# A change to a kernel

A Trainium2 kernel in raw Bass. Each change is traced through the code before it is run; then its result is given, and at the end why.

## The kernel

This version passes the check below. Parts that the changes do not touch are left out, as marked.

~~~python
from contextlib import ExitStack
import concourse.bass as bass
from concourse import mybir
F32 = mybir.dt.float32
F16 = mybir.dt.float16
ALU = mybir.AluOpType
ACT = mybir.ActivationFunctionType
AX = mybir.AxisListType
P = 128
BANK = 512
NEG = 1.0e10
LN_EPS = 1e-5
DEG_EPS = 1e-8
H_SCALE = 1024.0
T_SCALE = 0.5
LN2_15 = 10.397207708399179
NODE_HEADS = 4
def build(nc, x_in, adj, w_node, b_node, k_heads, wq, bq, wk, wv, bv, t_in, w2, w3, b3, out):
    N, D = x_in.shape
    NB = -(-N // P)
    LAST = N - (NB - 1) * P
    DT = D // P
    CHUNKS = [(c, min(BANK, N - c)) for c in range(0, N, BANK)]
    BPC = BANK // P
    NCH = len(CHUNKS)
    PIECES = [(0, P), (P, BANK - P)] + CHUNKS[1:]
    S_UNIT = H_SCALE * T_SCALE * float(D) ** 0.5
    L0_TURN_Y, L0_FIN, L0_HT = 2, 3, 5
    LOADS = [(0, 5), (5, NB - 1), (NB - 1, NB)]
    RING = 6
    assert NCH == 3 and DT == 2 and LAST > 64
    def rows(b):
        return LAST if b == NB - 1 else P
    def cols(b):
        return slice(b * P, b * P + rows(b))
    ctx = ExitStack()
    with ctx:
        def sb(name, shape, dt=F32):
            return ctx.enter_context(nc.sbuf_tensor(name, shape, dt))
        def sem(name):
            return ctx.enter_context(nc.semaphore(name))
        x = sb("x", [P, NB, D])
        h_parts = sb("h_parts", [P, 2, NB, 2, D], F16)
        adj_rows = sb("adj_rows", [P, 3, N])
        adj_scaled = sb("adj_scaled", [P, 2, N])
        adj16 = sb("adj16", [P, 2, N], F16)
        adjT = sb("adjT", [P, NB, N], F16)
        p_hi = sb("p_hi", [P, 2, N], F16)
        p_lo = sb("p_lo", [P, 2, N], F16)
        pT = sb("pT", [P, 2, 2 * NB * P], F16)
# ... lines 51 to 63 left out
        hT32 = sb("hT32", [P, DT, N])
        hT = sb("hT", [P, 2, DT, N], F16)
        t32 = sb("t32", [P, DT, BANK])
        tT = sb("tT", [P, 2, DT, N], F16)
# ... lines 68 to 74 left out
        mb_qk = sb("mb_qk", [P, DT])
# ... lines 76 to 82 left out
        one_minus_t = sb("one_minus_t", [P, 1])
# ... lines 84 to 97 left out
        deg = sb("deg", [P, NB])
        deg_eps = sb("deg_eps", [P, NB])
        dis = sb("dis", [P, NB])
        ps = ctx.enter_context(nc.psum_tensor("ps", [P, 8, BANK], F32))
        ps_flat = ps[:, :, :].rearrange("p a b -> p (a b)")
        ps16 = ps_flat.bitcast(F16)
        S_AT, T_AT = 0, 3 * BANK
        ps_adjT = ps16[:, 0:NB * P]
        ps_pT = ps16[:, 2 * T_AT:2 * T_AT + 2 * NB * P]
        ps_y = ps[:, 6, 0:D]
        ps_scores = ps_flat[:, S_AT:S_AT + N]
        ps_yT = ps[:, 7, 0:DT * P].rearrange("p (d r) -> p d r", d=DT)
        ps_big = ps_flat[:, 0:6 * BANK].rearrange("p (d n) -> p d n", d=DT)
# ... lines 111 to 124 left out
        ps_cleared = sem("ps_cleared")
# ... lines 126 to 136 left out
        lo_ready = sem("lo_ready")
        x_added = sem("x_added")
# ... lines 139 to 141 left out
        exp_ready = sem("exp_ready")
        exp32_ready = sem("exp32_ready")
        plo_ready = sem("plo_ready")
        adj16_ready = sem("adj16_ready")
        adj_scaled_ready = sem("adj_scaled_ready")
        deg_ready = sem("deg_ready")
        dege_ready = sem("dege_ready")
        dis_ready = sem("dis_ready")
        rden_ready = sem("rden_ready")
        p_turned = sem("p_turned")
        pT_ready = sem("pT_ready")
        adj_turned = sem("adj_turned")
        adjT_ready = sem("adjT_ready")
        y_mm = sem("y_mm")
# ... lines 156 to 159 left out
        head_ready = sem("head_ready")
        hT_mm = sem("hT_mm")
        hT32_ready = sem("hT32_ready")
        hThi_ready = sem("hThi_ready")
        hTlo_ready = sem("hTlo_ready")
        t_mm = sem("t_mm")
        t32_ready = sem("t32_ready")
        tThi_ready = sem("tThi_ready")
        tTlo_ready = sem("tTlo_ready")
        scores_mm = sem("scores_mm")
        logits_ready = max_ready
# ... lines 171 to 175 left out
        def adj_landed(eng, m):
            eng.wait_ge(adj_loaded[m % 3], 16 * (m // 3 + 1))
# ... lines 178 to 187 left out
        def _(sp):
# ... lines 189 to 207 left out
            for i, (a, z) in enumerate(LOADS[:-1]):
                sp.dma_start(x[:, a:z, :], x_in[a * P:z * P, :].rearrange("(b p) d -> p b d", p=P)
                             ).then_inc(x_loaded[i], 16)
            sp.dma_start(x[0:LAST, NB - 1, :], dram_rows(x_in, NB - 1)).then_inc(x_loaded[2], 16)
            for m in range(2 * NB):
                b = m % NB
                if m >= 3:
                    old = m - 3
                    if old < NB:
                        sp.wait_ge(exp_ready, old + 1)
                        sp.wait_ge(adj16_ready, old + 1)
                    else:
                        sp.wait_ge(adj_scaled_ready, old - NB + 1)
                        sp.wait_ge(deg_ready, old - NB + 1)
                sp.dma_start(adj_rows[0:rows(b), m % 3, :], dram_rows(adj, b)).then_inc(adj_loaded[m % 3], 16)
                if m == 1:
                    load_weights_early()
# ... lines 225 to 231 left out
        def _(pool):
# ... lines 233 to 242 left out
            def ln_scale(n):
# ... lines 244 to 253 left out
                g.tensor_tensor(rstd3[0:r, b:b + 1], var_eps[0:r, n:n + 1], minus_half[0:r, 0:1],
                                ALU.pow).then_inc(rstd3_ready, 1)
                pool.wait_ge(rstd3_ready, b + 1)
                pool.wait_ge(dis_ready, b + 1)
                g.tensor_tensor(rstd[0:r, n:n + 1], rstd3[0:r, b:b + 1], dis[0:r, b:b + 1],
                                ALU.mult).then_inc(rstd_ready, 1)
            def cast_adj(b):
                adj_landed(pool, b)
                if b >= 2:
                    pool.wait_ge(adj_turned, b - 1)
                g.tensor_scalar(adj16[0:rows(b), b % 2, :], adj_rows[0:rows(b), b % 3, :], 1.0, 1.0,
                                ALU.mult, ALU.mult).then_inc(adj16_ready, 1)
            def split_hT(b):
                pool.wait_ge(hT32_ready, b + 1)
                g.tensor_scalar(hT[:, 0, :, cols(b)], hT32[:, :, cols(b)], 1.0, 1.0,
                                ALU.mult, ALU.mult).then_inc(hThi_ready, 1)
                pool.wait_ge(hThi_ready, b + 1)
                g.tensor_tensor(hT[:, 1, :, cols(b)], hT32[:, :, cols(b)], hT[:, 0, :, cols(b)],
                                ALU.subtract).then_inc(hTlo_ready, 1)
            def split_t(c):
                a, w = CHUNKS[c]
                pool.wait_ge(t32_ready, 2 * c + 2)
                g.tensor_scalar(tT[:, 0, :, a:a + w], t32[:, :, 0:w], 1.0, 1.0,
                                ALU.mult, ALU.mult).then_inc(tThi_ready, 1)
                pool.wait_ge(tThi_ready, c + 1)
                g.tensor_tensor(tT[:, 1, :, a:a + w], t32[:, :, 0:w], tT[:, 0, :, a:a + w],
                                ALU.subtract).then_inc(tTlo_ready, 1)
            def prepare_weights():
                pool.wait_ge(w_loaded["k"], 16)
                g.tensor_tensor(k_sum, kh_raw[:, 0], kh_raw[:, 1], ALU.add).then_inc(ksum_ready, 1)
                g.tensor_tensor(kh_raw[:, 2], kh_raw[:, 2], kh_raw[:, 3], ALU.add).then_inc(ksum_ready, 1)
                pool.wait_ge(ksum_ready, 2)
                g.tensor_tensor(k_sum, k_sum, kh_raw[:, 2], ALU.add).then_inc(ksum_ready, 1)
                pool.wait_ge(ksum_ready, 3)
                g.tensor_scalar(k_sum, k_sum, 1.0 / NODE_HEADS, 1.0 / H_SCALE, ALU.mult, ALU.mult
                                ).then_inc(ksum_ready, 1)
                pool.wait_ge(w_loaded["bnode"], 16 * DT)
                for e in range(DT):
                    g.tensor_scalar(bnode_wide[:, e, :], ones[:, :], bnode[:, e:e + 1], H_SCALE,
                                    ALU.mult, ALU.mult).then_inc(bwide_ready, 1)
                pool.wait_ge(w_loaded["t"], 16)
                g.tensor_scalar(one_minus_t[:, :], ts[:, :], -1.0, 1.0, ALU.mult, ALU.add).then_inc(omt_ready, 1)
            for k, (a, z) in enumerate(LOADS):
                r = rows(a)
                pool.wait_ge(mv_ready, z)
                g.tensor_scalar(minus_mean[0:r, a:z], mean_var[0:r, a:z, 0], -1.0, 1.0, ALU.mult, ALU.mult
                                ).then_inc(mmean_ready, 1)
                g.tensor_scalar(var_eps[0:r, a:z], mean_var[0:r, a:z, 1], H_SCALE ** -2, LN_EPS * H_SCALE ** -2,
                                ALU.mult, ALU.add).then_inc(ve0_ready, 1)
                pool.wait_ge(ve0_ready, k + 1)
                g.tensor_tensor(rstd[0:r, a:z], var_eps[0:r, a:z], minus_half[0:r, 0:z - a], ALU.pow
                                ).then_inc(rstd0_ready, 1)
            cast_adj(0)
            cast_adj(1)
            prepare_weights()
            for s in range(NB + L0_HT + 1):
                if 0 <= s - L0_FIN < NB:
                    ln_scale(NB + s - L0_FIN)
                if 1 <= s and s + 1 < NB:
                    cast_adj(s + 1)
                b = s - L0_HT
                if 0 <= b < NB:
                    split_hT(b)
                    if b % BPC == BPC - 1 or b == NB - 1:
                        split_t(b // BPC)
            def scale_adj(b):
                adj_landed(pool, NB + b)
                if b >= 2:
                    pool.wait_ge(logits_ready, NB + b - 1)
                g.tensor_scalar(adj_scaled[0:rows(b), b % 2, :], adj_rows[0:rows(b), (NB + b) % 3, :],
                                2.0, S_UNIT, ALU.mult, ALU.mult).then_inc(adj_scaled_ready, 1)
            def add_bias(layer, b, bias):
                r = rows(b)
                wait_centred(pool, layer * NB + b)
# ... lines 328 to 352 left out
        def _(act):
            s_ = nc.scalar
            def ln_hi(n):
                layer, b = divmod(n, NB)
                r = rows(b)
                wait_centred(act, n)
                if layer:
                    act.wait_ge(rstd_ready, n - NB + 1)
                else:
                    act.wait_ge(rstd0_ready, load_of(b) + 1)
                if layer >= 2:
                    act.wait_ge(y_mm, NB * (layer - 1))
                s_.activation(h_parts[0:r, layer % 2, b, 0, :], centred[0:r, n % RING, :], ACT.Copy,
                              scale=rstd[0:r, n:n + 1]).then_inc(hi_ready, 1)
            def exp0(b):
                r = rows(b)
                act.wait_ge(shift_ready, b + 1)
                adj_landed(act, b)
                if b >= 2:
                    act.wait_ge(p_turned, b - 1)
                s_.activation(p_hi[0:r, b % 2, :], adj_rows[0:r, b % 3, :], ACT.Exp, bias=shift[0:r, b:b + 1],
                              scale=NEG, accum_out=den[0:r, b:b + 1]).then_inc(exp_ready, 1)
            def out_adjT(b):
                act.wait_ge(adj_turned, b + 1)
                s_.activation(adjT[:, :, cols(b)],
                              ps_adjT.rearrange("p (j i) -> p j i", j=NB)[:, :, 0:rows(b)], ACT.Copy
                              ).then_inc(adjT_ready, 1)
            def out_y(n):
                r = rows(n % NB)
                act.wait_ge(y_mm, n + 1)
                act.wait_ge(rden_ready, n + 1)
                if n >= 2:
                    act.wait_ge(y_turned, n - 1)
                s_.activation(y_rows[0:r, n % 2, :], ps_y[0:r, :], ACT.Copy, scale=rden[0:r, n:n + 1]
                              ).then_inc(y_ready, 1)
            def out_yT(n):
                r = rows(n % NB)
                act.wait_ge(y_turned, n + 1)
                if n >= 2:
                    act.wait_ge(fin_mm, n - 1)
                s_.activation(yT[:, n % 2, :, 0:r], ps_yT[:, :, 0:r], ACT.Copy).then_inc(yT_ready, 1)
            def out_hT(b):
                act.wait_ge(hT_mm, b + 1)
                s_.activation(hT32[:, :, cols(b)], ps[:, 2, 0:DT * P].rearrange("p (d r) -> p d r", d=DT)[:, :, 0:rows(b)],
                              ACT.Copy).then_inc(hT32_ready, 1)
            def out_t(c):
                a, w = CHUNKS[c]
                for d in range(DT):
                    act.wait_ge(t_mm, DT * c + d + 1)
                    if c:
                        act.wait_ge(tTlo_ready, c)
                    s_.activation(t32[:, d, 0:w], ps[:, (2, 5)[d], 0:w], ACT.Identity, bias=mb_qk[:, d:d + 1],
                                  scale=T_SCALE / H_SCALE).then_inc(t32_ready, 1)
            def out_weight(to, bank, done, count, ready, scale=1.0):
                act.wait_ge(done, count)
                s_.activation(to, ps[:, bank, :].rearrange("p (e f) -> p e f", e=DT), ACT.Copy, scale=scale
                              ).then_inc(ready, 1)
# ... lines 410 to 435 left out
            for b in range(NB):
# ... lines 437 to 439 left out
                if b in (0, 3):
                    exp0(b // 3)
                if b == 6:
                    out_adjT(0)
            for s in range(NB + L0_HT + 1):
                if 0 <= s - L0_TURN_Y < NB:
                    out_y(s - L0_TURN_Y)
                if 0 < s < NB - 1:
                    exp0(s + 1)
                if 0 < s < NB:
                    out_adjT(s)
                out_weights(s)
                if 0 <= s - L0_TURN_Y < NB:
                    out_yT(s - L0_TURN_Y)
                if 0 <= s - L0_FIN < NB:
                    ln_hi(NB + s - L0_FIN)
                b = s - L0_HT
                if 0 <= b < NB:
                    out_hT(b)
                    if b % BPC == BPC - 1 or b == NB - 1:
                        out_t(b // BPC)
            def degree(b):
                r = rows(b)
                adj_landed(act, NB + b)
                if b:
                    act.wait_ge(deg_ready, b)
                s_.activation(adj16[0:r, b % 2, :], adj_rows[0:r, (NB + b) % 3, :], ACT.Copy,
                              accum_out=deg[0:r, b:b + 1]).then_inc(deg_ready, 1)
            def exp1(b):
                r = rows(b)
                n = NB + b
                act.wait_ge(shift_ready, n + 1)
                if b >= 2:
                    act.wait_ge(plo_ready, b - 1)
                s_.activation(p_f32[0:r, b % 2, :], logits[0:r, b % 2, :], ACT.Exp, bias=shift[0:r, n:n + 1],
                              accum_out=den[0:r, n:n + 1]).then_inc(exp32_ready, 1)
                if b >= 2:
                    act.wait_ge(p_turned, n - 1)
                s_.activation(p_hi[0:r, b % 2, :], logits[0:r, b % 2, :], ACT.Exp, bias=shift[0:r, n:n + 1]
                              ).then_inc(exp_ready, 1)
            for s in range(NB + 4):
                if 0 <= s - 3 < NB:
                    out_y(NB + s - 3)
                if 0 <= s - 4 < NB:
                    ln_hi(2 * NB + s - 4)
                if s < NB:
                    degree(s)
                if 0 <= s - 3 < NB:
                    out_yT(NB + s - 3)
                if s < NB:
                    exp1(s)
            act.wait_ge(omt_ready, 1)
            for b in range(NB):
                act.wait_ge(hT_mm, NB + b + 1)
                s_.activation(hT32[:, :, cols(b)], ps_yT[:, :, 0:rows(b)], ACT.Copy, scale=one_minus_t[:, 0:1]
                              ).then_inc(hT32_ready, 1)
            for b in range(NB):
                ln_hi(3 * NB + b)
            act.wait_ge(big_mm, 2)
            for a, w in PIECES:
                s_.activation(yT_all[:, 1, a:a + w], ps_big[:, 1, a:a + w], ACT.Copy).then_inc(big_out_act, 1)
        @block.vector
        def _(dve):
# ... lines 503 to 517 left out
            def ln_centre(n):
                layer, b = divmod(n, NB)
                r = rows(b)
                dve.wait_ge(mv_ready, n + 1)
                if n >= RING:
                    dve.wait_ge(lo_ready, n - RING + 1)
                v.tensor_scalar(centred[0:r, n % RING, :], x[0:r, b, :], mean_var[0:r, n, 0:1], 0.0,
                                ALU.subtract, ALU.max).then_inc(centred_ready, 1)
            def ln_lo(n):
                layer, b = divmod(n, NB)
                r = rows(b)
                dve.wait_ge(hi_ready, n + 1)
                wait_centred(dve, n)
                if layer >= 2:
                    dve.wait_ge(y_mm, NB * (layer - 1))
                v.scalar_tensor_tensor(out=h_parts[0:r, layer % 2, b, 1, :], in0=centred[0:r, n % RING, :],
                                       scalar=rstd[0:r, n:n + 1], in1=h_parts[0:r, layer % 2, b, 0, :],
                                       op0=ALU.mult, op1=ALU.subtract).then_inc(lo_ready, 1)
            def max0(b):
                r = rows(b)
                adj_landed(dve, b)
                v.tensor_reduce(row_max[0:r, b:b + 1], adj_rows[0:r, b % 3, :], AX.X, ALU.max).then_inc(max_ready, 1)
                dve.wait_ge(max_ready, b + 1)
                v.tensor_scalar(shift[0:r, b:b + 1], row_max[0:r, b:b + 1], -NEG, None, ALU.mult
                                ).then_inc(shift_ready, 1)
            def out_pT(n):
                layer, b = divmod(n, NB)
                w = (1 + layer) * NB
                dve.wait_ge(p_turned, n + 1)
                if n >= 2:
                    dve.wait_ge(y_mm, n - 1)
                v.tensor_copy(pT[:, n % 2, 0:w * P].rearrange("p (j i) -> p j i", j=w)[:, :, 0:rows(b)],
                              ps_pT[:, 0:w * P].rearrange("p (j i) -> p j i", j=w)[:, :, 0:rows(b)]
                              ).then_inc(pT_ready, 1)
            def inverse(n):
                r = rows(n % NB)
                dve.wait_ge(exp_ready, n + 1)
                v.reciprocal(rden[0:r, n:n + 1], den[0:r, n:n + 1]).then_inc(rden_ready, 1)
            def add0(b):
                r = rows(b)
                dve.wait_ge(fin_mm, b + 1)
                if b == 0:
                    dve.wait_ge(wprod_ready, 2)
                if b >= 2:
                    dve.wait_ge(x_added, b - 1)
                v.tensor_tensor(head_out[0:r, b % 2, :], ps[0:r, 5, 0:D], bias0[0:r, :], ALU.add
                                ).then_inc(head_ready, 1)
                dve.wait_ge(head_ready, b + 1)
                v.scalar_tensor_tensor(out=x[0:r, b, :], in0=head_out[0:r, b % 2, :], scalar=0.0, in1=x[0:r, b, :],
                                       op0=ALU.max, op1=ALU.add).then_inc(x_added, 1)
# ... lines 568 to 578 left out
            for b in range(NB):
                ln_lo(b)
                if b % 2 == 0 and b + RING - 1 < NB:
                    ln_centre(b + RING - 1)
                if b == 4:
                    out_pT(0)
            inverse(0)
            for s in range(NB + L0_FIN + 1):
                if 0 < s < NB - 1:
                    max0(s + 1)
                if 0 <= s - L0_FIN < NB:
                    add0(s - L0_FIN)
                    ln_stats(NB + s - L0_FIN)
                    ln_centre(NB + s - L0_FIN)
                if 0 < s < NB:
                    inverse(s)
                    out_pT(s)
                if 0 <= s - L0_FIN < NB:
                    ln_lo(NB + s - L0_FIN)
            def logits_max(b):
                r = rows(b)
                n = NB + b
                dve.wait_ge(scores_mm, b + 1)
                dve.wait_ge(adj_scaled_ready, b + 1)
                if b >= 2:
                    dve.wait_ge(exp_ready, n - 1)
                v.tensor_tensor_reduce(logits[0:r, b % 2, :], ps_scores[0:r, :], adj_scaled[0:r, b % 2, :],
                                       1.0 / S_UNIT, -3.0e38, ALU.add, ALU.max, row_max[0:r, n:n + 1]
                                       ).then_inc(max_ready, 1)
                dve.wait_ge(max_ready, n + 1)
                v.tensor_scalar(shift[0:r, n:n + 1], row_max[0:r, n:n + 1], -1.0, LN2_15, ALU.mult, ALU.add
                                ).then_inc(shift_ready, 1)
# ... lines 611 to 618 left out
            def add1(b):
                r = rows(b)
                dve.wait_ge(fin_mm, NB + b + 1)
                dve.wait_ge(xb_ready, b + 1)
                v.tensor_tensor(x[0:r, b, :], ps[0:r, 7, 0:D], x[0:r, b, :], ALU.add).then_inc(x_added, 1)
            dve.wait_ge(t32_ready, DT * NCH)
            v.memset(ps_flat[:, T_AT + (2 * NB - 1) * P // 2:T_AT + NB * P], 0.0).then_inc(ps_cleared, 1)
            for s in range(NB + 4):
                if 0 <= s - 4 < NB:
                    add1(s - 4)
                    ln_stats(2 * NB + s - 4)
                    ln_centre(2 * NB + s - 4)
                if s < NB:
                    logits_max(s)
                if 0 <= s - 4 < NB:
                    ln_lo(2 * NB + s - 4)
                if 0 <= s - 1 < NB:
                    out_pT(NB + s - 1)
# ... lines 637 to 664 left out
        def _(pe):
# ... lines 666 to 680 left out
            def prepare_weights(s):
                if s == 0:
                    turn_weight("w_node", 5)
                if s == 1:
                    pe.wait_ge(wt_ready, 1)
                    pe.wait_ge(ksum_ready, 4)
                    product([ps[:, 5, d * D:(d + 1) * D] for d in range(DT)], tile_of(wn_T), lambda e: k_sum[:, e, :])
                    pe.wait_ge(bwide_ready, DT)
                    product([ps[:, 7, 0:D]], lambda e, m: bnode_wide[:, e, :], lambda e: k_sum[:, e, :])
                if s == 2:
                    turn_weight("wv", 2)
                if s == 3:
                    pe.wait_ge(wt_ready, 2)
                    turn_weight("w3", 2)
                    pe.wait_ge(wt_ready, 3)
                    pe.wait_ge(w_loaded["wq"], 16)
                    pe.wait_ge(w_loaded["wk"], 16)
                    product([ps[:, 2, d * D:(d + 1) * D] for d in range(DT)], tile_of(square["wq"]),
                            lambda e: square["wk"][:, e, :])
                if s == 4:
                    pe.wait_ge(wprod_ready, 3)
                    pe.wait_ge(w_loaded["bq"], 16 * DT)
                    product([ps[:, 2, d:d + 1] for d in range(DT)], tile_of(square["wk"]),
                            lambda e: bq_col[:, e:e + 1])
            def turn(dst, src, b, at):
                r = rows(b)
                for j in range(NB):
                    last = t.transpose(dst[0:rows(j), (at + j) * P:(at + j) * P + r], src[0:r, cols(j)],
                                       ident16[0:r, 0:r])
                return last
            def turn0(b):
                if b:
                    pe.wait_ge(pT_ready, b)
                    pe.wait_ge(adjT_ready, b)
                pe.wait_ge(exp_ready, b + 1)
                turn(ps_pT, p_hi[:, b % 2, :], b, 0).then_inc(p_turned, 1)
                pe.wait_ge(adj16_ready, b + 1)
                turn(ps_adjT, adj16[:, b % 2, :], b, 0).then_inc(adj_turned, 1)
            def weigh(n):
                layer, b = divmod(n, NB)
                r = rows(b)
                pe.wait_ge(pT_ready, n + 1)
                if n:
                    pe.wait_ge(y_ready, n)
                if n == NB:
                    pe.wait_ge(lo_ready, 2 * NB)
                terms = [(0, 0), (0, 1)] + [(1, 0)] * layer
                for j in range(NB):
                    if n == 0:
                        pe.wait_ge(lo_ready, j + 1)
                    for k, (pp, hp) in enumerate(terms):
                        tile = pT[0:rows(j), n % 2, (pp * NB + j) * P:(pp * NB + j) * P + r]
                        last = t.matmul(ps_y[0:r, :], tile, h_parts[0:rows(j), layer % 2, j, hp, :],
                                        start=(j == 0 and k == 0), stop=(j == NB - 1 and k == len(terms) - 1))
                last.then_inc(y_mm, 1)
            def turn_y(n):
                r = rows(n % NB)
                pe.wait_ge(y_ready, n + 1)
                if n >= NB + 1:
                    pe.wait_ge(x_added, n)
                elif n:
                    pe.wait_ge(yT_ready, n)
                else:
                    pe.wait_ge(wprod_ready, 2)
                for d in range(DT):
                    last = t.transpose(ps_yT[:, d, 0:r], y_rows[0:r, n % 2, d * P:(d + 1) * P], ident32[0:r, 0:r])
                last.then_inc(y_turned, 1)
            def final(n, bank, left):
                layer, b = divmod(n, NB)
                r = rows(b)
                for d in range(DT):
                    last = t.matmul(ps[0:r, bank, 0:D], left(d), w_fin[:, layer, d, :],
                                    start=(d == 0), stop=(d == DT - 1))
                last.then_inc(fin_mm, 1)
            def final_att(n, bank):
                pe.wait_ge(yT_ready, n + 1)
                if bank == 5 and n:
                    pe.wait_ge(head_ready, n)
                    if (n - 1 - L0_HT + L0_FIN) >= BPC - 1:
                        pe.wait_ge(t32_ready, DT * ((n - L0_HT + L0_FIN) // BPC))
                final(n, bank, lambda d: yT[:, n % 2, d, 0:rows(n % NB)])
            def turn_h(n, bank):
                layer, b = divmod(n, NB)
                r = rows(b)
                pe.wait_ge(lo_ready, n + 1)
                for d in range(DT):
                    for part in range(2):
                        last = t.matmul(ps[:, bank, d * P:d * P + r],
                                        h_parts[0:r, layer % 2, b, part, d * P:(d + 1) * P],
                                        ident16[0:r, 0:r], start=(part == 0), stop=(part == 1))
                last.then_inc(hT_mm, 1)
            def make_t(c):
                a, w = CHUNKS[c]
                last_block = min((c + 1) * BPC, NB)
                pe.wait_ge(hT32_ready, last_block)
                pe.wait_ge(head_ready, min(last_block + L0_HT - L0_FIN, NB))
                for m, bank in enumerate((2, 5)):
                    for d in range(DT):
                        last = t.matmul(ps[:, bank, 0:w], m_qk[:, d, m * P:(m + 1) * P], hT32[:, d, a:a + w],
                                        start=(d == 0), stop=(d == DT - 1))
                    last.then_inc(t_mm, 1)
            pe.wait_ge(ident_ready, 4)
            pe.wait_ge(ps_cleared, 2)
            for s in range(NB + L0_HT + 1):
                if 0 <= s - L0_FIN < NB:
# ... lines 786 to 790 left out
                    turn_y(s - L0_TURN_Y)
                if 0 <= s - 1 < NB:
                    weigh(s - 1)
                b = s - L0_HT
                if 0 <= b < NB:
                    if b == 0:
                        pe.wait_ge(wprod_ready, 4)
                    else:
                        pe.wait_ge(hT32_ready, b)
                        if b % BPC == 0:
                            pe.wait_ge(t32_ready, 2 * (b // BPC))
                    turn_h(NB + b, 2)
                    if b % BPC == BPC - 1 or b == NB - 1:
                        make_t(b // BPC)
            def scores(b):
                r = rows(b)
                if b:
                    pe.wait_ge(logits_ready, NB + b)
                else:
                    pe.wait_ge(hTlo_ready, NB)
                    pe.wait_ge(adjT_ready, NB)
                    pe.wait_ge(t32_ready, 2 * NCH)
                pe.wait_ge(tTlo_ready, b // BPC + 1)
                for c, (a, w) in enumerate(CHUNKS):
                    terms = [(d, tp, hp) for d in range(DT) for tp, hp in ((0, 0), (0, 1), (1, 0))]
                    for k, (d, tp, hp) in enumerate(terms):
                        last = t.matmul(ps[0:r, c, 0:w], tT[:, tp, d, cols(b)], hT[:, hp, d, a:a + w],
                                        start=(k == 0), stop=(k == len(terms) - 1))
                last.then_inc(scores_mm, 1)
            def turn1(b):
                n = NB + b
                pe.wait_ge(pT_ready, n)
                pe.wait_ge(exp_ready, n + 1)
                if b == 0:
                    pe.wait_ge(ps_cleared, 3)
                turn(ps_pT, p_hi[:, b % 2, :], b, 0)
                pe.wait_ge(plo_ready, b + 1)
                turn(ps_pT, p_lo[:, b % 2, :], b, NB).then_inc(p_turned, 1)
            for s in range(NB + 4):
                if 0 <= s - 4 < NB:
                    final_att(NB + s - 4, 7)
                if s < NB:
                    scores(s)
                if 0 <= s - 1 < NB:
                    turn1(s - 1)
                if 0 <= s - 3 < NB:
                    turn_y(NB + s - 3)
                if 0 <= s - 2 < NB:
                    weigh(NB + s - 2)
            def gather(layer, j, first, last_one, r=P):
                par = layer % 2
                for d in range(DT):
                    for part in range(2):
                        left = h_parts[0:r, par, j, part, d * P:(d + 1) * P]
                        for a, w in CHUNKS:
                            last = t.matmul(ps_big[:, d, a:a + w], left, adjT[0:r, j, a:a + w],
                                            start=(first and part == 0), stop=(last_one and part == 1))
                return last
            pe.wait_ge(x_added, 2 * NB)
            pe.wait_ge(pT_ready, 2 * NB)
            for j in range(NB):
                if j:
                    pe.wait_ge(hT32_ready, NB + j)
                turn_h(2 * NB + j, 7)
                last = gather(2, j, j == 0, j == NB - 1, rows(j))
            last.then_inc(big_mm, 1)
            def final_big(layer, b):
                piece = [k for k, (a, w) in enumerate(PIECES) if a <= b * P < a + w][0]
                pe.wait_ge(big_out, (layer - 2) * len(PIECES) + piece + 1)
                if layer == 3:
                    pe.wait_ge(big_out_act, piece + 1)
                elif b == 0:
                    pe.wait_ge(w2_ready, 1)
                if b >= 2:
                    pe.wait_ge(x_added, layer * NB + b - 1)
                final(layer * NB + b, 6 + b % 2, lambda d: yT_all[:, d, cols(b)])
            nxt = 5
            for b in range(nxt):
                final_big(2, b)
            pe.wait_ge(big_out, len(PIECES))
            for j in range(NB):
                pe.wait_ge(lo_ready, 3 * NB + j + 1)
                last = gather(3, j, j == 0, j == NB - 1, rows(j))
                for b in range(nxt, min(nxt + 2, NB)):
                    final_big(2, b)
                nxt += 2
            last.then_inc(big_mm, 1)
            pe.wait_ge(x_added, 3 * NB)
            for b in range(NB):
                final_big(3, b)
INS = ["x", "adj", "L0_gnn_W_node", "L0_gnn_b_node", "L0_gnn_K", "L1_gnn_Wq", "L1_gnn_bq", "L1_gnn_Wk",
       "L1_gnn_Wv", "L1_gnn_bv", "L2_gnn_t", "L2_gnn_weight", "L3_gnn_W", "L3_gnn_b"]
def kernel(**inputs):
# ... lines 884 to 888 left out
    for name in INS:
        a = np.ascontiguousarray(inputs[name])
        arrays[f"in_{name}"] = a
        args.append(nc.dram_tensor(f"in_{name}", a.shape, mybir.dt.from_np(a.dtype), kind="ExternalInput").ap())
    args.append(nc.dram_tensor("out_x", inputs["x"].shape, F32, kind="ExternalOutput").ap())
# ... lines 894 to 897 left out
~~~

## The check

Each version is built for the chip and then run in the instruction-level simulator with its race detector on. The run must end, and the outputs must be finite and agree with the reference within bounds. A version can fail by a data race, a semaphore race, a deadlock, NaN or inf, wrong values, a read of memory that it has not written, or a refusal by the build. The simulator fills memory that was never written with NaN and refuses most reads of bytes that still belong to an earlier tile. The race detector takes semaphore waits and drains, with what follows from them, as order. Queue order serves between TensorE's matmuls and transposes, except in the row-tile case below; on another engine it does not order a compute instruction's write after an earlier compute instruction's read, whatever the distance. It also counts as data races, when nothing orders them, two engines on one PSUM bank and 32-partition quadrant, reads included; two matmuls from different row tiles of one tiling mode into one bank and quadrant; and two Pool instructions in which different Q7 cores both read or both write the same 16 partitions, the cores being counted from each operand's start partition. A wait on an engine's compute instruction covers its earlier compute instructions. Most reads of SBUF or PSUM bytes last written under another tensor's name are refused, padding included.

## Change 1, to the kernel above

~~~diff
--- before.py
+++ after.py
@@ -26,8 +26,11 @@
     PIECES = [(0, P), (P, BANK - P)] + CHUNKS[1:]
     S_UNIT = H_SCALE * T_SCALE * float(D) ** 0.5
     L0_TURN_Y, L0_FIN, L0_HT = 2, 3, 5
+    T_STEP = [min((c + 1) * BPC, NB) + L0_HT for c in range(NCH - 1)]
+    T_BANKS = [(2, 5)] * (NCH - 1) + [(4, 5)]
     LOADS = [(0, 5), (5, NB - 1), (NB - 1, NB)]
     RING = 6
+    EARLY = [(0, 1), (1, 2), (2, 3)]
     assert NCH == 3 and DT == 2 and LAST > 64
     def rows(b):
         return LAST if b == NB - 1 else P
@@ -102,7 +105,8 @@
         ps_flat = ps[:, :, :].rearrange("p a b -> p (a b)")
         ps16 = ps_flat.bitcast(F16)
         S_AT, T_AT = 0, 3 * BANK
-        ps_adjT = ps16[:, 0:NB * P]
+        ps_adjT = ps16[:, 2 * T_AT:2 * T_AT + NB * P]
+        ps_pT0 = [ps16[:, 2 * at:2 * at + NB * P] for at in (S_AT, T_AT)]
         ps_pT = ps16[:, 2 * T_AT:2 * T_AT + 2 * NB * P]
         ps_y = ps[:, 6, 0:D]
         ps_scores = ps_flat[:, S_AT:S_AT + N]
@@ -142,7 +146,6 @@
         exp_ready = sem("exp_ready")
         exp32_ready = sem("exp32_ready")
         plo_ready = sem("plo_ready")
-        adj16_ready = sem("adj16_ready")
         adj_scaled_ready = sem("adj_scaled_ready")
         deg_ready = sem("deg_ready")
         dege_ready = sem("dege_ready")
@@ -215,7 +218,6 @@
                     old = m - 3
                     if old < NB:
                         sp.wait_ge(exp_ready, old + 1)
-                        sp.wait_ge(adj16_ready, old + 1)
                     else:
                         sp.wait_ge(adj_scaled_ready, old - NB + 1)
                         sp.wait_ge(deg_ready, old - NB + 1)
@@ -257,12 +259,6 @@
                 pool.wait_ge(dis_ready, b + 1)
                 g.tensor_tensor(rstd[0:r, n:n + 1], rstd3[0:r, b:b + 1], dis[0:r, b:b + 1],
                                 ALU.mult).then_inc(rstd_ready, 1)
-            def cast_adj(b):
-                adj_landed(pool, b)
-                if b >= 2:
-                    pool.wait_ge(adj_turned, b - 1)
-                g.tensor_scalar(adj16[0:rows(b), b % 2, :], adj_rows[0:rows(b), b % 3, :], 1.0, 1.0,
-                                ALU.mult, ALU.mult).then_inc(adj16_ready, 1)
             def split_hT(b):
                 pool.wait_ge(hT32_ready, b + 1)
                 g.tensor_scalar(hT[:, 0, :, cols(b)], hT32[:, :, cols(b)], 1.0, 1.0,
@@ -270,14 +266,11 @@
                 pool.wait_ge(hThi_ready, b + 1)
                 g.tensor_tensor(hT[:, 1, :, cols(b)], hT32[:, :, cols(b)], hT[:, 0, :, cols(b)],
                                 ALU.subtract).then_inc(hTlo_ready, 1)
-            def split_t(c):
+            def t_hi(c):
                 a, w = CHUNKS[c]
                 pool.wait_ge(t32_ready, 2 * c + 2)
                 g.tensor_scalar(tT[:, 0, :, a:a + w], t32[:, :, 0:w], 1.0, 1.0,
                                 ALU.mult, ALU.mult).then_inc(tThi_ready, 1)
-                pool.wait_ge(tThi_ready, c + 1)
-                g.tensor_tensor(tT[:, 1, :, a:a + w], t32[:, :, 0:w], tT[:, 0, :, a:a + w],
-                                ALU.subtract).then_inc(tTlo_ready, 1)
             def prepare_weights():
                 pool.wait_ge(w_loaded["k"], 16)
                 g.tensor_tensor(k_sum, kh_raw[:, 0], kh_raw[:, 1], ALU.add).then_inc(ksum_ready, 1)
@@ -303,19 +296,15 @@
                 pool.wait_ge(ve0_ready, k + 1)
                 g.tensor_tensor(rstd[0:r, a:z], var_eps[0:r, a:z], minus_half[0:r, 0:z - a], ALU.pow
                                 ).then_inc(rstd0_ready, 1)
-            cast_adj(0)
-            cast_adj(1)
             prepare_weights()
             for s in range(NB + L0_HT + 1):
                 if 0 <= s - L0_FIN < NB:
                     ln_scale(NB + s - L0_FIN)
-                if 1 <= s and s + 1 < NB:
-                    cast_adj(s + 1)
-                b = s - L0_HT
-                if 0 <= b < NB:
-                    split_hT(b)
-                    if b % BPC == BPC - 1 or b == NB - 1:
-                        split_t(b // BPC)
+                if s in T_STEP:
+                    t_hi(T_STEP.index(s))
+                if 0 <= s - L0_HT < NB:
+                    split_hT(s - L0_HT)
+            t_hi(NCH - 1)
             def scale_adj(b):
                 adj_landed(pool, NB + b)
                 if b >= 2:
@@ -372,6 +361,22 @@
                     act.wait_ge(p_turned, b - 1)
                 s_.activation(p_hi[0:r, b % 2, :], adj_rows[0:r, b % 3, :], ACT.Exp, bias=shift[0:r, b:b + 1],
                               scale=NEG, accum_out=den[0:r, b:b + 1]).then_inc(exp_ready, 1)
+            def out_pT0(b):
+                act.wait_ge(p_turned, b + 1)
+                if b >= 2:
+                    act.wait_ge(y_mm, b - 1)
+                s_.activation(pT[:, b % 2, 0:NB * P].rearrange("p (j i) -> p j i", j=NB)[:, :, 0:rows(b)],
+                              ps_pT0[b % 2].rearrange("p (j i) -> p j i", j=NB)[:, :, 0:rows(b)], ACT.Copy
+                              ).then_inc(pT_ready, 1)
+            def degree(b):
+                r = rows(b)
+                adj_landed(act, NB + b)
+                if b:
+                    act.wait_ge(deg_ready, b)
+                if b >= 2:
+                    act.wait_ge(adj_turned, b - 1)
+                s_.activation(adj16[0:r, b % 2, :], adj_rows[0:r, (NB + b) % 3, :], ACT.Copy,
+                              accum_out=deg[0:r, b:b + 1]).then_inc(deg_ready, 1)
             def out_adjT(b):
                 act.wait_ge(adj_turned, b + 1)
                 s_.activation(adjT[:, :, cols(b)],
@@ -401,7 +406,7 @@
                     act.wait_ge(t_mm, DT * c + d + 1)
                     if c:
                         act.wait_ge(tTlo_ready, c)
-                    s_.activation(t32[:, d, 0:w], ps[:, (2, 5)[d], 0:w], ACT.Identity, bias=mb_qk[:, d:d + 1],
+                    s_.activation(t32[:, d, 0:w], ps[:, T_BANKS[c][d], 0:w], ACT.Identity, bias=mb_qk[:, d:d + 1],
                                   scale=T_SCALE / H_SCALE).then_inc(t32_ready, 1)
             def out_weight(to, bank, done, count, ready, scale=1.0):
                 act.wait_ge(done, count)
@@ -440,31 +445,28 @@
                 if b in (0, 3):
                     exp0(b // 3)
                 if b == 6:
-                    out_adjT(0)
+                    out_pT0(0)
             for s in range(NB + L0_HT + 1):
                 if 0 <= s - L0_TURN_Y < NB:
                     out_y(s - L0_TURN_Y)
                 if 0 < s < NB - 1:
                     exp0(s + 1)
                 if 0 < s < NB:
-                    out_adjT(s)
+                    out_pT0(s)
                 out_weights(s)
                 if 0 <= s - L0_TURN_Y < NB:
                     out_yT(s - L0_TURN_Y)
                 if 0 <= s - L0_FIN < NB:
                     ln_hi(NB + s - L0_FIN)
-                b = s - L0_HT
-                if 0 <= b < NB:
-                    out_hT(b)
-                    if b % BPC == BPC - 1 or b == NB - 1:
-                        out_t(b // BPC)
-            def degree(b):
-                r = rows(b)
-                adj_landed(act, NB + b)
-                if b:
-                    act.wait_ge(deg_ready, b)
-                s_.activation(adj16[0:r, b % 2, :], adj_rows[0:r, (NB + b) % 3, :], ACT.Copy,
-                              accum_out=deg[0:r, b:b + 1]).then_inc(deg_ready, 1)
+                if s in T_STEP:
+                    out_t(T_STEP.index(s))
+                if s == NB:
+                    degree(0)
+                if s == NB + 1:
+                    out_adjT(0)
+                if 0 <= s - L0_HT < NB:
+                    out_hT(s - L0_HT)
+            out_t(NCH - 1)
             def exp1(b):
                 r = rows(b)
                 n = NB + b
@@ -480,9 +482,11 @@
             for s in range(NB + 4):
                 if 0 <= s - 3 < NB:
                     out_y(NB + s - 3)
+                if 1 <= s - 2 < NB:
+                    out_adjT(s - 2)
                 if 0 <= s - 4 < NB:
                     ln_hi(2 * NB + s - 4)
-                if s < NB:
+                if 0 < s < NB:
                     degree(s)
                 if 0 <= s - 3 < NB:
                     out_yT(NB + s - 3)
@@ -491,7 +495,9 @@
             act.wait_ge(omt_ready, 1)
             for b in range(NB):
                 act.wait_ge(hT_mm, NB + b + 1)
-                s_.activation(hT32[:, :, cols(b)], ps_yT[:, :, 0:rows(b)], ACT.Copy, scale=one_minus_t[:, 0:1]
+                s_.activation(hT32[:, :, cols(b)],
+                              ps[:, 6 + b % 2, 0:DT * P].rearrange("p (d r) -> p d r", d=DT)[:, :, 0:rows(b)],
+                              ACT.Copy, scale=one_minus_t[:, 0:1]
                               ).then_inc(hT32_ready, 1)
             for b in range(NB):
                 ln_hi(3 * NB + b)
@@ -541,11 +547,10 @@
                 v.tensor_scalar(shift[0:r, b:b + 1], row_max[0:r, b:b + 1], -NEG, None, ALU.mult
                                 ).then_inc(shift_ready, 1)
             def out_pT(n):
-                layer, b = divmod(n, NB)
-                w = (1 + layer) * NB
+                b = n % NB
+                w = 2 * NB
                 dve.wait_ge(p_turned, n + 1)
-                if n >= 2:
-                    dve.wait_ge(y_mm, n - 1)
+                dve.wait_ge(y_mm, n - 1)
                 v.tensor_copy(pT[:, n % 2, 0:w * P].rearrange("p (j i) -> p j i", j=w)[:, :, 0:rows(b)],
                               ps_pT[:, 0:w * P].rearrange("p (j i) -> p j i", j=w)[:, :, 0:rows(b)]
                               ).then_inc(pT_ready, 1)
@@ -553,6 +558,12 @@
                 r = rows(n % NB)
                 dve.wait_ge(exp_ready, n + 1)
                 v.reciprocal(rden[0:r, n:n + 1], den[0:r, n:n + 1]).then_inc(rden_ready, 1)
+            def t_lo(c):
+                a, w = CHUNKS[c]
+                dve.wait_ge(t32_ready, 2 * c + 2)
+                dve.wait_ge(tThi_ready, c + 1)
+                v.tensor_tensor(tT[:, 1, :, a:a + w], t32[:, :, 0:w], tT[:, 0, :, a:a + w],
+                                ALU.subtract).then_inc(tTlo_ready, 1)
             def add0(b):
                 r = rows(b)
                 dve.wait_ge(fin_mm, b + 1)
@@ -580,8 +591,6 @@
                 ln_lo(b)
                 if b % 2 == 0 and b + RING - 1 < NB:
                     ln_centre(b + RING - 1)
-                if b == 4:
-                    out_pT(0)
             inverse(0)
             for s in range(NB + L0_FIN + 1):
                 if 0 < s < NB - 1:
@@ -592,9 +601,10 @@
                     ln_centre(NB + s - L0_FIN)
                 if 0 < s < NB:
                     inverse(s)
-                    out_pT(s)
                 if 0 <= s - L0_FIN < NB:
                     ln_lo(NB + s - L0_FIN)
+                if s in T_STEP:
+                    t_lo(T_STEP.index(s))
             def logits_max(b):
                 r = rows(b)
                 n = NB + b
@@ -621,8 +631,6 @@
                 dve.wait_ge(fin_mm, NB + b + 1)
                 dve.wait_ge(xb_ready, b + 1)
                 v.tensor_tensor(x[0:r, b, :], ps[0:r, 7, 0:D], x[0:r, b, :], ALU.add).then_inc(x_added, 1)
-            dve.wait_ge(t32_ready, DT * NCH)
-            v.memset(ps_flat[:, T_AT + (2 * NB - 1) * P // 2:T_AT + NB * P], 0.0).then_inc(ps_cleared, 1)
             for s in range(NB + 4):
                 if 0 <= s - 4 < NB:
                     add1(s - 4)
@@ -630,6 +638,9 @@
                     ln_centre(2 * NB + s - 4)
                 if s < NB:
                     logits_max(s)
+                if s == 0:
+                    t_lo(NCH - 1)
+                    v.memset(ps_flat[:, T_AT + (2 * NB - 1) * P // 2:T_AT + NB * P], 0.0).then_inc(ps_cleared, 1)
                 if 0 <= s - 4 < NB:
                     ln_lo(2 * NB + s - 4)
                 if 0 <= s - 1 < NB:
@@ -709,12 +720,16 @@
                                        ident16[0:r, 0:r])
                 return last
             def turn0(b):
+                if b >= 2:
+                    pe.wait_ge(pT_ready, b - 1)
+                pe.wait_ge(exp_ready, b + 1)
+                turn(ps_pT0[b % 2], p_hi[:, b % 2, :], b, 0).then_inc(p_turned, 1)
+            def turn_adj(b):
                 if b:
-                    pe.wait_ge(pT_ready, b)
-                    pe.wait_ge(adjT_ready, b)
-                pe.wait_ge(exp_ready, b + 1)
-                turn(ps_pT, p_hi[:, b % 2, :], b, 0).then_inc(p_turned, 1)
-                pe.wait_ge(adj16_ready, b + 1)
+                    pe.wait_ge(pT_ready, NB + b + 1)
+                else:
+                    pe.wait_ge(pT_ready, NB)
+                pe.wait_ge(deg_ready, b + 1)
                 turn(ps_adjT, adj16[:, b % 2, :], b, 0).then_inc(adj_turned, 1)
             def weigh(n):
                 layer, b = divmod(n, NB)
@@ -756,8 +771,9 @@
                 pe.wait_ge(yT_ready, n + 1)
                 if bank == 5 and n:
                     pe.wait_ge(head_ready, n)
-                    if (n - 1 - L0_HT + L0_FIN) >= BPC - 1:
-                        pe.wait_ge(t32_ready, DT * ((n - L0_HT + L0_FIN) // BPC))
+                    made = sum(n + L0_FIN > step for step in T_STEP)
+                    if made:
+                        pe.wait_ge(t32_ready, DT * made)
                 final(n, bank, lambda d: yT[:, n % 2, d, 0:rows(n % NB)])
             def turn_h(n, bank):
                 layer, b = divmod(n, NB)
@@ -773,12 +789,45 @@
                 a, w = CHUNKS[c]
                 last_block = min((c + 1) * BPC, NB)
                 pe.wait_ge(hT32_ready, last_block)
-                pe.wait_ge(head_ready, min(last_block + L0_HT - L0_FIN, NB))
-                for m, bank in enumerate((2, 5)):
+                pe.wait_ge(head_ready, min(last_block + L0_HT - L0_FIN + 1, NB))
+                if c == NCH - 1:
+                    pe.wait_ge(adjT_ready, 1)
+                for m, bank in enumerate(T_BANKS[c]):
                     for d in range(DT):
                         last = t.matmul(ps[:, bank, 0:w], m_qk[:, d, m * P:(m + 1) * P], hT32[:, d, a:a + w],
                                         start=(d == 0), stop=(d == DT - 1))
                     last.then_inc(t_mm, 1)
+            def scores(b, chunks):
+                r = rows(b)
+                if b:
+                    pe.wait_ge(logits_ready, NB + b)
+                else:
+                    pe.wait_ge(pT_ready, NB)
+                pe.wait_ge(tTlo_ready, b // BPC + 1)
+                for c in chunks:
+                    a, w = CHUNKS[c]
+                    if b == 0:
+                        pe.wait_ge(hTlo_ready, min((c + 1) * BPC, NB))
+                    terms = [(d, tp, hp) for d in range(DT) for tp, hp in ((0, 0), (0, 1), (1, 0))]
+                    for k, (d, tp, hp) in enumerate(terms):
+                        last = t.matmul(ps[0:r, c, 0:w], tT[:, tp, d, cols(b)], hT[:, hp, d, a:a + w],
+                                        start=(k == 0), stop=(k == len(terms) - 1))
+                if NCH - 1 in chunks:
+                    last.then_inc(scores_mm, 1)
+            def gather(layer, j):
+                par, r = layer % 2, rows(j)
+                if layer == 2 and j == 0:
+                    pe.wait_ge(logits_ready, 2 * NB)
+                    pe.wait_ge(pT_ready, 2 * NB)
+                    pe.wait_ge(adjT_ready, NB)
+                pe.wait_ge(lo_ready, layer * NB + j + 1)
+                for d in range(DT):
+                    for part in range(2):
+                        left = h_parts[0:r, par, j, part, d * P:(d + 1) * P]
+                        for a, w in CHUNKS:
+                            last = t.matmul(ps_big[:, d, a:a + w], left, adjT[0:r, j, a:a + w],
+                                            start=(j == 0 and part == 0), stop=(j == NB - 1 and part == 1))
+                return last
             pe.wait_ge(ident_ready, 4)
             pe.wait_ge(ps_cleared, 2)
             for s in range(NB + L0_HT + 1):
@@ -791,37 +840,29 @@
                     turn_y(s - L0_TURN_Y)
                 if 0 <= s - 1 < NB:
                     weigh(s - 1)
+                if s in T_STEP:
+                    make_t(T_STEP.index(s))
+                if s == NB + 1:
+                    turn_adj(0)
+                if s in (NB + 2, NB + 3):
+                    scores(0, [s - NB - 2])
                 b = s - L0_HT
                 if 0 <= b < NB:
                     if b == 0:
                         pe.wait_ge(wprod_ready, 4)
                     else:
                         pe.wait_ge(hT32_ready, b)
-                        if b % BPC == 0:
-                            pe.wait_ge(t32_ready, 2 * (b // BPC))
+                        made = sum(s >= step for step in T_STEP)
+                        if made:
+                            pe.wait_ge(t32_ready, DT * made)
                     turn_h(NB + b, 2)
-                    if b % BPC == BPC - 1 or b == NB - 1:
-                        make_t(b // BPC)
-            def scores(b):
-                r = rows(b)
-                if b:
-                    pe.wait_ge(logits_ready, NB + b)
-                else:
-                    pe.wait_ge(hTlo_ready, NB)
-                    pe.wait_ge(adjT_ready, NB)
-                    pe.wait_ge(t32_ready, 2 * NCH)
-                pe.wait_ge(tTlo_ready, b // BPC + 1)
-                for c, (a, w) in enumerate(CHUNKS):
-                    terms = [(d, tp, hp) for d in range(DT) for tp, hp in ((0, 0), (0, 1), (1, 0))]
-                    for k, (d, tp, hp) in enumerate(terms):
-                        last = t.matmul(ps[0:r, c, 0:w], tT[:, tp, d, cols(b)], hT[:, hp, d, a:a + w],
-                                        start=(k == 0), stop=(k == len(terms) - 1))
-                last.then_inc(scores_mm, 1)
             def turn1(b):
                 n = NB + b
-                pe.wait_ge(pT_ready, n)
+                if b:
+                    pe.wait_ge(adjT_ready, b)
                 pe.wait_ge(exp_ready, n + 1)
                 if b == 0:
+                    pe.wait_ge(t32_ready, DT * NCH)
                     pe.wait_ge(ps_cleared, 3)
                 turn(ps_pT, p_hi[:, b % 2, :], b, 0)
                 pe.wait_ge(plo_ready, b + 1)
@@ -830,29 +871,28 @@
                 if 0 <= s - 4 < NB:
                     final_att(NB + s - 4, 7)
                 if s < NB:
-                    scores(s)
+                    scores(s, range(NCH) if s else [NCH - 1])
+                if s == 0:
+                    make_t(NCH - 1)
                 if 0 <= s - 1 < NB:
                     turn1(s - 1)
                 if 0 <= s - 3 < NB:
                     turn_y(NB + s - 3)
                 if 0 <= s - 2 < NB:
                     weigh(NB + s - 2)
-            def gather(layer, j, first, last_one, r=P):
-                par = layer % 2
-                for d in range(DT):
-                    for part in range(2):
-                        left = h_parts[0:r, par, j, part, d * P:(d + 1) * P]
-                        for a, w in CHUNKS:
-                            last = t.matmul(ps_big[:, d, a:a + w], left, adjT[0:r, j, a:a + w],
-                                            start=(first and part == 0), stop=(last_one and part == 1))
-                return last
-            pe.wait_ge(x_added, 2 * NB)
-            pe.wait_ge(pT_ready, 2 * NB)
+                if 1 <= s - 1 < NB:
+                    turn_adj(s - 1)
+                if s > NB:
+                    for j in range(*EARLY[s - NB - 1]):
+                        gather(2, j)
             for j in range(NB):
-                if j:
-                    pe.wait_ge(hT32_ready, NB + j)
-                turn_h(2 * NB + j, 7)
-                last = gather(2, j, j == 0, j == NB - 1, rows(j))
+                if j == 1:
+                    pe.wait_ge(x_added, 2 * NB)
+                if j >= 2:
+                    pe.wait_ge(hT32_ready, NB + j - 1)
+                turn_h(2 * NB + j, 6 + j % 2)
+                if j >= EARLY[-1][1]:
+                    last = gather(2, j)
             last.then_inc(big_mm, 1)
             def final_big(layer, b):
                 piece = [k for k, (a, w) in enumerate(PIECES) if a <= b * P < a + w][0]
@@ -869,8 +909,7 @@
                 final_big(2, b)
             pe.wait_ge(big_out, len(PIECES))
             for j in range(NB):
-                pe.wait_ge(lo_ready, 3 * NB + j + 1)
-                last = gather(3, j, j == 0, j == NB - 1, rows(j))
+                last = gather(3, j)
                 for b in range(nxt, min(nxt + 2, NB)):
                     final_big(2, b)
                 nxt += 2
~~~

### Trace

1. Hunks in diff order.
   - Constants: adds `T_STEP`, `T_BANKS` (the last chunk of t moves to banks 4 and 5) and `EARLY`.
   - PSUM views: `ps_adjT` moves to bank 3 upward; `ps_pT0` alternates between banks 0-1 and banks 3-4.
   - SP and Pool: `adj16_ready` and `cast_adj` go; `split_t` becomes `t_hi`.
   - ACT: adds `out_pT0`; moves `degree` and `out_adjT`; `out_t` reads `T_BANKS`; the late `hT32` copies read banks 6 and 7.
   - DVE: `out_pT` serves layer 1 only; adds `t_lo`; moves the memset.
   - PE: splits `turn0` from `turn_adj`; splits `scores(0)` by chunk; moves the last `make_t`; starts `gather` early; alternates `turn_h` between banks 6 and 7.

2. Sizes. N is not printed. `NCH == 3` gives NB between 9 and 12. `T_STEP` is [9, 13]. The DVE loop `range(NB + L0_FIN + 1)` ends at s = NB+3, so t_lo(1) at s = 13 needs NB >= 10. `scores(0, [1])` at s = NB+3 waits `hTlo_ready` 8, which needs turn_h(7) at s = 12; for NB = 9 that comes later in the same PE step. The schedule therefore fits NB = 10 and up; at NB = 9 it would deadlock. NB = 10 is used below, with steps 9 and 13 inside every loop.

3. Layer 0 turning. turn0(0) writes banks 0-1 and turn0(1) banks 3-4. turn0(2) waits `pT_ready` 1, so ACT has drained slot 0; turn0(9) waits 8. `out_pT0(2)` waits `y_mm` 1, so weigh(0) has finished reading that pT slot. `p_hi` is refilled after `p_turned` b-1. Weight work uses banks 2, 5 and 7, so no bank is shared. These hand-offs hold.

4. Does losing `adj16_ready` let SP overwrite `adj_rows` too early? Layer-0 readers are now max0 and exp0. exp0 waits `shift_ready`, which follows the max; SP waits `exp_ready`. In layer 1, SP still waits `adj_scaled_ready` and `deg_ready`. Covered.

5. turn_adj(0) at s = 11 waits `pT_ready` 10 and `deg_ready` 1; degree(0) is at ACT s = 10 and out_adjT(0) at s = 11. degree(2) waits `adj_turned` 1 before reusing adj16 slot 0. In layer 1, turn_adj(1) at PE s = 2 waits `pT_ready` 12, produced by out_pT(11). turn1(2) at s = 3 waits `adjT_ready` 2, from ACT s = 3, whose earlier out_y(10) needs weigh(10) at PE s = 2. No cycle there.

6. Chunks of t. make_t(0) at s = 9 waits `hT32_ready` 4 (blocks through s = 8) and `head_ready` min(7, 10), which covers the add0(6) read of bank 5, since final_att(6) is at s = 9. make_t(1) at s = 13 waits 8 and 10. turn_h then waits `t32_ready` 2 or 4, freeing bank 2. The last chunk follows scores(0, [2]): it waits `hT32_ready` 10, `head_ready` 10 and `adjT_ready` 1, so bank 4 has been drained. out_t(2) waits `tTlo_ready` 2, from t_lo(1) at DVE s = 13.

7. Is there a cycle at the layer boundary? logits_max(0) needs `scores_mm` 1, which PE issues before make_t(2). t_lo(2) then needs `t32_ready` 6 from ACT (ahead of its exp1 loop) and `tThi_ready` 3 from Pool after its splits. turn1(0) needs `ps_cleared` 3 and comes after scores(1), which needs only logits_max(1). The memset in bank 5 follows t_lo(2)'s wait on `t32_ready` 6, so ACT has finished with that bank. No cycle.

8. `pT_ready` has two incrementing engines. The first DVE increment needs `p_turned` 11, and turn1(0) comes after PE waited `pT_ready` 10. The ACT increments are therefore complete: no semaphore race.

9. What do the padding rows hold? `turn` writes only `dst[0:rows(j), ...]`, so for j = NB-1 rows LAST..127 keep older contents. `out_pT` copies `ps_pT[:, ...]` on all 128 partitions. Block NB-1 (the last hi block) sits at fp16 columns 1152:1280 from T_AT, that is fp32 columns 576:640, which is bank 4, columns 64:128. The start-up clears are in omitted lines.

10. Before the change, t went to banks 2 and 5 only. The memset covers fp32 columns 1216:1280 from T_AT, the last lo block, in bank 5. Bank 4 needed no second clear because no t landed there. Chunk 0 of t had already written all of bank 5, so that memset cures t contents rather than unwritten bytes.

11. The new `T_BANKS` entry `(4, 5)` writes `ps[:, bank, 0:w]`, on 128 partitions, with w = 128 + LAST > 192. Columns 64:128 of bank 4 are fully overwritten by fp32 t values. The retained memset still covers only the last lo block, and no printed instruction clears bank 4 before out_pT(10).

12. Is that harmful? The fp32 words are then read through `ps16` as fp16. The low half of a word is arbitrary mantissa bits, and a five-bit exponent field of all ones occurs in about one of 32. Each padding row has 64 such halves, so with LAST < 128 a NaN or inf is practically certain in out_pT(10). The same rows feed out_adjT(1).

13. Do they reach the result? `weigh` reads `pT[0:rows(j)]` and `gather` reads `adjT[0:r, j, ...]`, so the outputs stay clean. The NaN arises on the way, in a DVE copy and later in an ACT copy. The old memset, placed after all t was drained, indicates that such a copy is not tolerated.

14. Remaining places. Early gather(2, 0..2) waits `logits_ready` 20, `pT_ready` 20 and `adjT_ready` 10; banks 0-5 are then free, and layer 1's tail uses banks 6 and 7. turn_h(20) takes bank 6 after turn_y(19) waited `y_ready` 20; bank 7 waits `x_added` 20; j >= 2 waits `hT32_ready` NB+j-1, covering the copy of j-2. Whether `big_out` covers the last copies before final_big lies in omitted lines.

15. Weighing. The printed waits order the new schedule for NB >= 10. The certain flaw, when the last block is partial, is the uncleared padding in bank 4 read as fp16. It is met at out_pT(NB), ahead of any output. Two doubts remain: a full last block would hide it, and NB = 9 would deadlock. The forecast is NaN or inf on the way.

Verdict before the run: it produces NaN or inf (chance of passing: 25 in 100).

### Result

The version produced NaN or inf.

~~~text
NonfiniteError: ps has 103 nan elements, 0.028575550426136364%
~~~

## Trying a fix

Steps 11 and 12 found it. 103 NaNs at 0.0285756% mean 360448 elements, 128 × 2816, so `out_pT(NB)` has NB 11, not 10; the uncleared padding is bank 4, columns 128:192. The repair must zero it after `t32_ready` 6 and before `turn1(0)`.

~~~diff
--- before.py
+++ after.py
@@ -641,4 +641,5 @@
                 if s == 0:
                     t_lo(NCH - 1)
+                    v.memset(ps_flat[:, T_AT + (NB - 1) * P // 2:T_AT + NB * P // 2], 0.0)
                     v.memset(ps_flat[:, T_AT + (2 * NB - 1) * P // 2:T_AT + NB * P], 0.0).then_inc(ps_cleared, 1)
                 if 0 <= s - 4 < NB:
~~~

Both memsets follow `t_lo(NCH - 1)`, whose `t32_ready` 6 wait frees banks 4 and 5. The counted second memset covers the first, so `ps_cleared` 3 still holds `turn1(0)` back. Later turns write only valid rows, leaving the zeros for `out_pT` and `out_adjT`. The NaN hid everything later: early gathers and bank 6, where `final_big(2, 0)` relies on the left-out waits behind `big_out`. That remains the main doubt; passing is likely. Chance of passing: 85 in 100.

The patched version failed with a data race.

~~~text
PsumBankConflict: PSUM bank conflict (core 0): PE WRITE(ps) and the earlier DVE READ(ps) both use PSUM bank 3, partitions 0-31, and nothing orders them: the earlier instruction is DVE instruction #153 and engine PE is only synchronized with DVE instructions through #152. Two engines may not access one 2048-byte PSUM bank within the same 32-partition quadrant at the same time, reads included and whether or not their bytes overlap (here partitions 0-127 on DVE and 0-127 on PE): the bank is one single-ported RAM per partition and the hardware does not arbitrate. On trn2 the NEFF runs to completion and NRT reports TRAINIUM_NC_ERROR_TYPE_PSUM_COLLISION (NRT_EXEC_COMPLETED_WITH_ERR, code 1004), a colliding read can return corrupted data and a colliding Activation or DVE write is mostly dropped; measured for every pairing of a PE write, an Activation read or write and a DVE read or write in one block, clean across quadrants and across banks. Order the two with a semaphore wait, or put them on different banks. (neuron-cc's scheduler fences such pairs, in a pass concourse does not run; Tile s
~~~

### A second try, on top of the first

The first fault is gone; a second, which it hid, shows. PE writes bank 3 unordered against DVE instruction #153, a DVE read of `ps`. The change replaced `pT_ready` n in `turn1` by `adjT_ready` b. For b ≥ 2, `turn_adj(b - 1)` has already waited `pT_ready` NB+b. But `turn_adj(0)` runs in layer 0 and waits only `pT_ready` NB. `turn1(1)` therefore overwrites banks 3 and 4 while `out_pT(NB)` may still read them, and `weigh(NB)`, which would wait for that copy, comes later in PE step 2. Step 5 examined only `turn1(2)`. The repair must give `turn1(1)` `pT_ready` NB+1; restoring the count n beside the `adjT_ready` wait states the hand-off for every block. The other printed `turn` hand-offs hold. The message is cut after "Tile s".

~~~diff
--- before.py
+++ after.py
@@ -860,4 +860,5 @@
             def turn1(b):
                 n = NB + b
+                pe.wait_ge(pT_ready, n)
                 if b:
                     pe.wait_ge(adjT_ready, b)
~~~

`turn1(1)` now follows `out_pT(NB)`. That copy needs only `turn1(0)` and earlier `y_mm` counts, and DVE reaches it after `logits_max(1)`, whose scores PE issues before `turn1(0)`; no cycle arises. For other blocks the count was already implied. The remaining risk is the tail: bank 6 passes from the last `hT32` copy to `final_big(2, 0)` under waits that are likely among the left-out lines. Passing remains likely. Chance of passing: 86 in 100.

The patched version passed the check.

The pass confirms both repairs together: the last-block tiles in banks 4 and 5 are cleared before `turn1(0)`, and `turn1(1)` follows `out_pT(NB)`. The first hunk alone failed, the second was not run alone, and the patched version was not run on a chip. The restored wait adds order only at b == 1. The change's overlap otherwise stays. The first forecast's bank 6 doubt rested on left-out lines; no race was reported there.

## Why change 1 failed

The first message supplies the rule: a NaN read in `ps` is refused. Before the change t used banks 2 and 5, so bank 4 never held it. `weigh` and `gather` read only `rows(j)`, so the NaN never enters a sum: the zeros satisfy the checker, and this fault would not change a chip's result.

The second message's rule is one engine at a time per bank and quadrant. `pT_ready` n protected `turn1(1)` before.

The trace in hindsight. Steps 9 to 12 decided the first fault. The result settles NB at 11 rather than the example's 10, so the NB = 9 doubt falls away and the last block is partial.

Step 7 is false where it says that scores(1) "needs only logits_max(1)". It waits `logits_ready` NB + 1, which is logits_max(0)'s increment, and `tTlo_ready` 1.

Step 15 is false: "The printed waits order the new schedule". For `turn1(1)`, `adjT_ready` 1 was already given by out_adjT(0), and the second run reported the race. Step 5 had tried only turn1(2). On a chip that race risks the PSUM collision that the Trainium skill's PSUM page describes. The patched version restores the wait and passed.

The start-up clears and the waits behind `big_out` stayed unseen.

To carry over. When a change gives a PSUM bank a new tenant, list every later copy that reads rows or columns its writer skips, under the other dtype, and check that each such tile is cleared after the new tenant's last write, or that the copy leaves it out. When a wait is exchanged for another semaphore, test the first trips, where the new count may already be met.
